# A change to a kernel

A Trainium2 kernel in Tile for eight cores. Each change is traced through the code before it is run; then its result is given, and at the end why.

## The inputs

The reference program's inputs, by name, type and shape, before any split over the cores:

~~~text
x: bfloat16 [2708, 512]
adj: bfloat16 [2708, 2708]
L1_gnn_Wks: bfloat16 [8, 512, 64]
L1_gnn_Wqs: bfloat16 [8, 512, 64]
L1_gnn_Wvs: bfloat16 [8, 512, 64]
L1_gnn_Wo: bfloat16 [8, 64, 512]
L2_gnn_W1: bfloat16 [512, 512]
L2_gnn_b1: bfloat16 [512]
L2_gnn_W3: bfloat16 [512, 512]
L2_gnn_b3: bfloat16 [512]
L2_gnn_Wf: bfloat16 [512, 512]
L2_gnn_bf: bfloat16 [512]
L3_gnn_W: bfloat16 [512, 512]
L3_gnn_b: bfloat16 [512]
~~~

## The kernel

This version passes the check below.

~~~python
from concourse import mybir
import concourse.bass as bass
from concourse.masks import make_identity
A = mybir.ActivationFunctionType
O = mybir.AluOpType
X = mybir.AxisListType
BF = mybir.dt.bfloat16
F32 = mybir.dt.float32
N = 2708
D = 512
P = 113
T3 = 3
R = 339
NC = 8
W2 = NC * R
G = NC * P
GRP = [list(range(8))]
ET = mybir.EngineType
SUM_MIN, SUM_MAX = 1e-30, 1e30
SYNC = mybir.DependencyInfo(mybir.DependencyClass.Sync, mybir.DependencyReason.DATA)
def input_shard_spec():
    return {}
def kernel(tc, ins, outs):
    with tc.sbuf_pool(name="sb", bufs=1) as sb, tc.psum_pool(name="ps", bufs=2) as pp:
        with tc.manual_schedule(engines={ET.PE, ET.Activation, ET.DVE, ET.Pool}):
            good, redo = body(tc, ins, outs, sb, pp)
        with tc.If(good < P):
            redo()
def body(tc, ins, outs, sb, pp):
    nc = tc.nc
    out = outs[0]
    x, adj = ins["x"], ins["adj"]
    pid_s = nc.sync.partition_id()
    start_s = nc.sync.snap((pid_s >> 1) * 677 + (pid_s % 2) * 338).with_bounds(min_val=0, max_val=N - R)
    pid_v = nc.vector.partition_id()
    xo = sb.tile([P, T3, D], BF, name="xo")
    adjn = sb.tile([P, T3, W2], BF, name="adjn", tag="big")
    nc.sync.dma_start(out=xo[:], in_=x[bass.ds(start_s, R), :].rearrange("(t p) f -> p t f", p=P))
    for t in range(T3):
        nc.gpsimd.memset(adjn[:, t, :].rearrange("p (k c) -> p k c", k=4)[:, :, R : R + 1], 0.0)
    for t in range(T3):
        rows = adj[bass.ds(start_s + t * P, P), :].rearrange("p (k c) -> p k c", k=4)
        dst = adjn[:, t, :].rearrange("p (k c) -> p k c", k=4)
        nc.sync.dma_start(out=dst[:, :, 0:R], in_=rows[:, :, 0:R])
        nc.sync.dma_start(out=dst[:, :, R + 1 : 2 * R], in_=rows[:, :, R : 2 * R - 1])
    ones = sb.tile([128, 512], BF, name="ones")
    nc.vector.memset(ones[:], 1.0)
    ident = sb.tile([128, 128], BF, name="ident")
    make_identity(nc, ident[:])
    mhalf = sb.tile([P, 8], F32, name="mhalf")
    nc.vector.memset(mhalf[:], -0.5)
    act0 = sb.tile([P, 8], F32, name="act0")
    nc.scalar.activation(act0[:], mhalf[:], A.Exp)
    def s_tile():
        return pp.tile([128, 2, 512], F32, name="s_ps", tag="s")
    def m_tile(k, shape=None, dt=F32):
        return pp.tile(shape or [128, 512], dt, name=f"m{k}_ps", tag=f"m{k}", bufs=1)
    def c_tile(shape=None, dt=F32):
        return pp.tile(shape or [128, 512], dt, name="c_ps", tag="c")
    warm = m_tile(0)
    def keep_warm(n, first=False):
        for i in range(n):
            nc.tensor.matmul(warm[:, 8:512], ones[:, 0:128], ones[:, 0:504], start=first and i == 0, stop=True, skip_group_check=True)
    keep_warm(14, True)
    h = sb.tile([P, T3, D], BF, name="h")
    mv = sb.tile([P, T3, 2], F32, name="mv")
    rstd = sb.tile([P, T3, 2], F32, name="rstd")
    def ln_stats(src, t):
        st = sb.tile([P, 6], F32, name="st", tag="st", bufs=3)
        nc.vector.bn_stats(st[:], src[:, t, :])
        nc.vector.bn_aggr(mv[:, t, :], st[:])
        nc.gpsimd.tensor_scalar(mv[:, t, 1:2], mv[:, t, 1:2], 1e-5, None, O.add)
        nc.gpsimd.tensor_tensor(rstd[:, t, 0:1], mv[:, t, 1:2], mhalf[:, 0:1], O.pow)
        nc.gpsimd.tensor_scalar(rstd[:, t, 1:2], mv[:, t, 0:1], rstd[:, t, 0:1], -1.0, O.mult, O.mult)
    def ln_act(src, t):
        return nc.scalar.activation(h[:, t, :], src[:, t, :], A.Relu, bias=rstd[:, t, 1:2], scale=rstd[:, t, 0:1])
    def send(cc, k, dst, src, repeat="R p f -> S p R f"):
        inc = cc.remote_dma_broadcast_einops(dst, src, remote_sem=cc.sems[k], repeat=repeat)
        cc.wait_inc(cc.sems[k], inc, acquire=[dst])
    g1 = sb.tile([P, NC, T3, D], BF, name="g1")
    g2 = sb.tile([P, NC, T3, 528], BF, name="g2")
    g2y = g2[:, :, :, 0:D]
    vall = g2[:].rearrange("p r t (j c) -> p r t j c", j=4)
    maskn = sb.tile([P, T3, W2], BF, name="maskn")
    incT = sb.tile([P, 24, T3, 114], BF, name="incT")
    adjT = sb.tile([P, 24, T3, 114], BF, name="adjT")
    cnt = sb.tile([P, T3], F32, name="cnt")
    sv = sb.tile([P, T3], F32, name="sv")
    rdeg0 = sb.tile([P, T3], F32, name="rdeg0")
    dsv = sb.tile([P, T3, P], BF, name="dsv")
    def count(t):
        nc.vector.tensor_scalar(maskn[:, t, :], adjn[:, t, :], 0.0, 0.0, O.is_gt, O.add, accum_out=cnt[:, t : t + 1])
        nc.gpsimd.tensor_scalar(sv[:, t : t + 1], cnt[:, t : t + 1], 1e-24, None, O.max)
        nc.gpsimd.tensor_tensor(sv[:, t : t + 1], sv[:, t : t + 1], mhalf[:, 0:1], O.pow)
        nc.vector.tensor_scalar(dsv[:, t, :], ident[:P, :P], sv[:, t : t + 1], None, O.mult)
    slots = {}
    def tr_evict(k, dstT, eng):
        q, g = k // 3, k % 3
        tl = slots[k]
        cp = nc.scalar.copy if eng == "A" else nc.vector.tensor_copy
        if k % 3 < 2:
            d = dstT[:, 8 * g : 8 * g + 8, q, 0:P].rearrange("p (a b) c -> p a b c", a=2)
            cp(d, tl[:P, :, 0 : 4 * P].rearrange("p a (b c) -> p a b c", b=4))
        else:
            for a in range(2):
                cp(dstT[:, 8 * g + 4 * a : 8 * g + 4 * a + 4, q, 0:P], tl[a][:P, 0 : 4 * P].rearrange("p (b c) -> p b c", b=4))
    def tr_mm(k, with_mask):
        q, g = k // 3, k % 3
        tl = slots[k]
        for i in range(8):
            c0 = (8 * g + i) * P
            bank = tl[:, i // 4, :] if k % 3 < 2 else tl[i // 4]
            o = bank[:P, (i % 4) * P : (i % 4 + 1) * P]
            if with_mask:
                nc.tensor.matmul(o, maskn[:, q, c0 : c0 + P], dsv[:, q, :], start=False, stop=True, skip_group_check=True)
            else:
                nc.tensor.matmul(o, adjn[:, q, c0 : c0 + P], ident[:P, :P], start=(i % 4 == 0), stop=True, skip_group_check=True)
    def tr_adj(k, eng):
        slots[k] = s_tile() if k % 3 < 2 else [c_tile(), c_tile()]
        tr_mm(k, False)
        tr_evict(k, adjT, eng)
    def tr_inc(k, eng):
        tr_mm(k, True)
        tr_evict(k, incT, eng)
    def degree(q):
        for m in range(24):
            nc.tensor.matmul(warm[:P, q : q + 1], incT[:, m, q, 0:P], ones[:P, 0:1], start=False, stop=(m == 23), skip_group_check=True)
        nc.vector.reciprocal(rdeg0[:, q : q + 1], warm[:P, q : q + 1])
    vx = sb.tile([P, T3, 4, 132], BF, name="vx")
    def startup(first_h):
        last = [first_h(0)]
        count(0)
        tr_adj(0, "A")
        tr_adj(1, "A")
        last.append(first_h(1))
        keep_warm(6)
        tr_inc(0, "D")
        tr_adj(2, "A")
        last.append(first_h(2))
        lasts.extend(last)
        count(1)
        nc.gpsimd.memset(vx[:], 1.0)
        tr_inc(1, "A")
        tr_adj(3, "A")
        tr_inc(2, "D")
        count(2)
        keep_warm(2)
        tr_adj(4, "A")
        tr_inc(3, "A")
        tr_adj(5, "D")
        degree(0)
    lasts = []
    with tc.collective(replica_groups=GRP, shared_outs=[g1[:]], sems=3) as cc:
        for t in range(T3):
            ln_stats(xo, t)
        def first_h(t):
            a = ln_act(xo, t)
            send(cc, t, g1[:, :, t, :], h[:, t, :])
            return a
        startup(first_h)
    def wdma(out_, in_, after):
        d = nc.sync.dma_start(out=out_, in_=in_)
        tc.add_manual_dep(d.ins, after.ins.name, SYNC, reason="loads behind the gathers")
    def load_wh(name, ap):
        w = sb.tile([128, 4, NC, 64], BF, name=name)
        for c in range(4):
            wdma(w[:, c], ap[:, c * 128 : (c + 1) * 128, :].rearrange("h p k -> p h k"), last_h)
        return w
    last_h = lasts[-1]
    wk = load_wh("wk", ins["L1_gnn_Wks"])
    wq = load_wh("wq", ins["L1_gnn_Wqs"])
    wv = load_wh("wv", ins["L1_gnn_Wvs"])
    def late_weights(after):
        bvec = sb.tile([128, 2, 4], BF, name="bvec")
        brow = sb.tile([1, 2, D], BF, name="brow")
        b13 = sb.tile([128, 2, 4], F32, name="b13")
        ws = []
        aps = (
            ("wo", ins["L1_gnn_Wo"].rearrange("h k f -> (h k) f")),
            ("w1", ins["L2_gnn_W1"]), ("w3", ins["L2_gnn_W3"]), ("wf", ins["L2_gnn_Wf"]), ("wl", ins["L3_gnn_W"]),
        )
        for i, (name, ap) in enumerate(aps):
            w = sb.tile([128, 4, D], BF, name=name)
            wdma(w[:], ap.rearrange("(c p) f -> p c f", p=128), after)
            ws.append(w)
            if i == 0:
                wdma(bvec[:, 0, :], ins["L2_gnn_b1"].rearrange("(c p) -> p c", p=128), after)
                wdma(bvec[:, 1, :], ins["L2_gnn_b3"].rearrange("(c p) -> p c", p=128), after)
                wdma(brow[:, 0, :], ins["L2_gnn_bf"].rearrange("(o f) -> o f", o=1), after)
                wdma(brow[:, 1, :], ins["L3_gnn_b"].rearrange("(o f) -> o f", o=1), after)
        return ws, bvec, brow, b13
    mrow = sb.tile([P, T3], F32, name="mrow")
    zrow = sb.tile([P, T3], F32, name="zrow")
    dm = sb.tile([P, T3, P], BF, name="dm")
    dz = sb.tile([P, T3, P], BF, name="dz")
    mb = sb.tile([128, R], BF, name="mb")
    zb = sb.tile([128, R], BF, name="zb")
    junk = g2[:].rearrange("p r t f -> p (r t f)")
    f0 = junk[:, 0 : W2 // 2]
    f1 = junk[:, W2 // 2 : W2 // 2 + 3 * (W2 // 4)].rearrange("p (t c) -> p t c", t=3)
    def tie_rows(part):
        hw = W2 // 4
        if part < 3:
            nc.vector.tensor_tensor(f0, adjn[:, part, 0 : W2 // 2], adjn[:, part, W2 // 2 :], O.max)
            nc.vector.tensor_tensor(f1[:, part, :], f0[:, 0:hw], f0[:, hw:], O.max)
        else:
            nc.vector.tensor_tensor(f1[:, :, 0:339], f1[:, :, 0:339], f1[:, :, 339:678], O.max)
            nc.vector.tensor_tensor(f1[:, :, 0:169], f1[:, :, 0:169], f1[:, :, 170:339], O.max)
            nc.vector.tensor_reduce(mrow[:], f1[:, :, 0:170], X.X, O.max)
            nc.vector.tensor_scalar(mrow[:], mrow[:], 1.0, None, O.max)
            nc.vector.tensor_scalar(zrow[:], mrow[:], 1.0, None, O.is_equal)
            for t in range(T3):
                nc.vector.tensor_scalar(dm[:, t, :], ident[:P, :P], mrow[:, t : t + 1], None, O.mult)
                nc.vector.tensor_scalar(dz[:, t, :], ident[:P, :P], zrow[:, t : t + 1], None, O.mult)
    def tie_bcast():
        pm = m_tile(0)
        for t in range(T3):
            nc.tensor.matmul(pm[:, t * P : (t + 1) * P], ones[:P, 0:128], dm[:, t, :], start=(t == 0), stop=True, skip_group_check=True)
        nc.vector.tensor_copy(mb[:], pm[:, :R])
        nc.vector.tensor_scalar(zb[:], mb[:], 1.0, None, O.is_equal)
    tT = maskn[:].rearrange("p t f -> p (t f)").rearrange("p (q t r c) -> p q t r c", q=3, t=3, r=8)
    adv = adjT[:].rearrange("p (r t) q c -> p r t q c", t=3)
    def tie_mask(q, t):
        nc.vector.tensor_tensor(
            tT[:, q, t], adv[:, :, t, q, 0:P], mb[:P, q * P : (q + 1) * P].unsqueeze(1).to_broadcast([P, 8, P]), O.is_equal
        )
        if t == q:
            flat = tT[:, q, q].rearrange("p r c -> p (r c)")
            blk = flat[:, bass.ds(nc.vector.snap(pid_v * P), P)]
            nc.vector.tensor_tensor(blk, blk, dz[:, q, :], O.max)
    x1 = sb.tile([P, T3, D], F32, name="x1")
    kT = sb.tile([128, T3, 4, P], BF, name="kT")
    qT = sb.tile([128, T3, 4, P], BF, name="qT")
    kall = sb.tile([128, T3, 4, G], BF, name="kall", tag="big")
    def rows_T(src, k):
        pt = m_tile(k, [128, 4, 256], BF)
        hT = sb.tile([128, 4, P], BF, name="hT", tag="hT", bufs=2)
        for c in range(4):
            nc.tensor.matmul(pt[:, c, 0:P], src[:, c * 128 : (c + 1) * 128], ident[:P, :P], is_transpose=True, start=True, stop=True)
        nc.vector.tensor_copy(hT[:], pt[:, :, 0:P])
        return hT
    def l0_part(ps, q, a, b):
        for i in range(a, b):
            t, r = i // 8, i % 8
            nc.tensor.matmul(ps[:P, :], incT[:, r * 3 + t, q, 0:P], g1[:, r, t, :], start=(i == 0), stop=(i == 23))
    x1_keep = nc.dram_tensor("x1_keep", [P, T3, D], F32).ap()
    def l0_fin(ps, q):
        nc.vector.scalar_tensor_tensor(x1[:, q, :], ps[:P, :], rdeg0[:, q : q + 1], xo[:, q, :], O.mult, O.add)
        nc.sync.dma_start(out=x1_keep[:, q, :], in_=x1[:, q, :])
        ln_stats(x1, q)
    def proj_T(w, hT, k, done):
        pk = m_tile(k)
        for j in range(4):
            for c in range(4):
                nc.tensor.matmul(
                    pk[:, j * P : (j + 1) * P], w[:, c, 2 * j : 2 * j + 2, :].rearrange("p h k -> p (h k)"), hT[:, c, :],
                    start=(c == 0 and j == 0), stop=(c == 3), skip_group_check=True,
                )
            if j == 1:
                yield
        done(pk[:, 0 : 4 * P].rearrange("p (j q) -> p j q", j=4))
        yield
    def project(cc, q, ks, with_z=True):
        hT = rows_T(h[:, q, :], ks[0])
        yield
        def k_done(pk):
            (nc.vector.tensor_copy if q else nc.scalar.copy)(kT[:, q], pk)
            send(cc, 2 * q, kall[:, q].rearrange("p j (r c) -> p j r c", r=8), kT[:, q], "R p j f -> S p j R f")
        yield from proj_T(wk, hT, ks[1], k_done)
        pv = m_tile(ks[2])
        for c in range(4):
            nc.tensor.matmul(pv[:P, :], hT[:, c, :], wv[:, c].rearrange("p h k -> p (h k)"), start=(c == 0), stop=(c == 3))
            if c == 1:
                yield
        nc.vector.tensor_copy(
            vx[:, q, :, 0:130].rearrange("p j (h k) -> p j h k", h=2)[:, :, :, 0:64],
            pv[:P, :].rearrange("p (j h k) -> p j h k", j=4, h=2),
        )
        send(cc, 2 * q + 1, g2[:, :, q, :], vx[:, q].rearrange("p j c -> p (j c)"))
        yield
        def q_done(pq):
            if not with_z:
                nc.vector.tensor_copy(qT[:, q], pq)
                return
            nc.vector.tensor_tensor(qT[:, q], pq, zb[:, q * P : (q + 1) * P].unsqueeze(1).to_broadcast([128, 4, P]), O.mult)
        yield from proj_T(wq, hT, ks[3], q_done)
    def run(g, n):
        for _ in range(n):
            next(g)
    NE = 5
    HW = 4 * P
    em = [sb.tile([P, 2 * HW + 16], BF, name=f"em{i}") for i in range(NE)]
    for i in range(NE):
        nc.gpsimd.memset(em[i][:, 2 * HW :], 0.0)
    units = [(q, t, j, hf) for q in range(T3) for t in range(T3) for j in range(4) for hf in range(2)]
    sps, accs = {}, {}
    def qk(u):
        if u >= len(units):
            return
        q, t, j, hf = units[u]
        sp = sps[u] = s_tile()
        for i in range(4):
            r = hf * 4 + i
            for hh in range(2):
                nc.tensor.matmul(
                    sp[:P, hh, i * P : (i + 1) * P],
                    kall[hh * 64 : hh * 64 + 64, t, j, r * P : (r + 1) * P], qT[hh * 64 : hh * 64 + 64, q, j, :],
                    start=(i == 0), stop=True, skip_group_check=True,
                )
    def soft(u):
        q, t, j, hf = units[u]
        e = sb.tile([P, 2, HW], BF, name="e", tag="e", bufs=3)
        m = em[u % NE]
        a = nc.scalar.activation(e[:], sps.pop(u)[:P, :, 0:HW], A.Exp, scale=0.125)
        mask = tT[:, q, t, hf * 4 : hf * 4 + 4, :].rearrange("p r c -> p (r c)").unsqueeze(1).to_broadcast([P, 2, HW])
        nc.vector.tensor_tensor(m[:, 0 : 2 * HW].rearrange("p (a b) -> p a b", a=2), e[:], mask, O.mult)
        return a
    def av(u):
        q, t, j, hf = units[u]
        if q not in accs:
            accs[q] = [c_tile(), c_tile()]
        for hh in range(2):
            a = accs[q][(2 * j + hh) // 4]
            col = ((2 * j + hh) % 4) * 65
            for i in range(4):
                nc.tensor.matmul(
                    a[:, col : col + 65], em[u % NE][:, hh * HW + i * P : hh * HW + i * P + 128], vall[:, hf * 4 + i, t, j, hh * 65 : hh * 65 + 65],
                    start=(t == 0 and col == 0 and hf == 0 and i == 0), stop=(t == 2 and hf == 1 and i == 3), skip_group_check=True,
                )
    rec = sb.tile([P, T3, NC], F32, name="rec")
    def attn_out(cc, q, on_act):
        oq = sb.tile([P, NC, 64], BF, name="oq", tag="oq", bufs=1)
        for i in range(2):
            v = accs[q][i][:P, 0:260].rearrange("p (h k) -> p h k", h=4)
            r = rec[:, q, 4 * i : 4 * i + 4]
            nc.vector.reciprocal(r, v[:, :, 64])
            nc.vector.tensor_tensor(oq[:, 4 * i : 4 * i + 4], v[:, :, 0:64], r.unsqueeze(2).to_broadcast([P, 4, 64]), O.mult)
        yield
        yield
        oT = rows_T(oq[:].rearrange("p h k -> p (h k)"), 0)
        yield
        yield
        po = m_tile(1)
        for j in range(4):
            nc.tensor.matmul(po[:P, :], oT[:, j, :], wo[:, j, :], start=(j == 0), stop=(j == 3))
            if j == 1:
                yield
        yield
        nc.vector.tensor_tensor(x1[:, q, :], po[:P, :], x1[:, q, :], O.add)
        yield
        yield
        ln_stats(x1, q)
        yield
        yield
        if on_act:
            ln_act(x1, q)
        else:
            hp = sb.tile([P, D], BF, name="hp", tag="hp", bufs=1)
            nc.vector.tensor_scalar(hp[:], x1[:, q, :], rstd[:, q, 0:1], rstd[:, q, 1:2], O.mult, O.add)
            yield
            nc.vector.tensor_scalar(h[:, q, :], hp[:], 0.0, None, O.max)
        if cc is not None:
            send(cc, q, g1[:, :, q, :], h[:, q, :])
    def step(u):
        a = soft(u)
        qk(u + 2)
        if u > 0:
            av(u - 1)
        return a
    acc0 = m_tile(1)
    tr_inc(4, "A")
    l0_part(acc0, 0, 0, 4)
    tie_rows(0)
    tr_adj(6, "A")
    l0_part(acc0, 0, 4, 8)
    tr_inc(5, "D")
    tr_adj(7, "A")
    l0_part(acc0, 0, 8, 12)
    degree(1)
    tie_rows(1)
    tr_inc(6, "A")
    tr_adj(8, "A")
    l0_part(acc0, 0, 12, 18)
    tr_inc(7, "D")
    l0_part(acc0, 0, 18, 24)
    tr_inc(8, "A")
    l0_fin(acc0, 0)
    tie_rows(2)
    tie_rows(3)
    acc1 = c_tile()
    l0_part(acc1, 1, 0, 8)
    degree(2)
    l0_part(acc1, 1, 8, 11)
    ln_act(x1, 0)
    with tc.collective(replica_groups=GRP, shared_outs=[kall[:], g2[:]], sems=6) as cc:
        pr0 = project(cc, 0, (1, 0, 1, 0))
        run(pr0, 1)
        l0_part(acc1, 1, 11, 14)
        run(pr0, 2)
        l0_part(acc1, 1, 14, 16)
        run(pr0, 2)
        l0_part(acc1, 1, 16, 18)
        tie_bcast()
        l0_part(acc1, 1, 18, 20)
        run(pr0, 2)
        l0_part(acc1, 1, 20, 24)
        l0_fin(acc1, 1)
        tie_mask(0, 0)
        acc2 = m_tile(1)
        l0_part(acc2, 2, 0, 16)
        tie_mask(0, 1)
        ln_act(x1, 1)
        pr1 = project(cc, 1, (0, 0, 0, 0))
        run(pr1, 1)
        l0_part(acc2, 2, 16, 18)
        run(pr1, 2)
        l0_part(acc2, 2, 18, 21)
        run(pr1, 2)
        l0_part(acc2, 2, 21, 24)
        tie_mask(0, 2)
        l0_fin(acc2, 2)
        qk(0)
        qk(1)
        pr2 = project(cc, 2, (0, 1, 0, 1))
        for u in range(12):
            a = step(u)
            if u == 4:
                ln_act(x1, 2)
            if u >= 5 and u < 10:
                run(pr2, 1)
            if u >= 10:
                run(pr1, 1)
    with tc.collective(replica_groups=GRP, shared_outs=[g1[:]], sems=3) as cc:
        hooks = []
        for u in range(12, len(units)):
            a = step(u)
            if u == 16:
                (wo, w1, w3, wf, wl), bvec, brow, b13 = late_weights(a)
            if u % 24 == 0:
                hooks.append(attn_out(cc, u // 24 - 1, False))
            for g in hooks:
                next(g, None)
            if u in (41, 43):
                run(pr2, 1)
            if u in (15, 17, 19, 37, 39, 45):
                k = (15, 17, 19, 37, 39, 45).index(u)
                tie_mask(1 + k // 3, k % 3)
            if u == 47:
                nc.vector.tensor_copy(b13[:], bvec[:])
        av(len(units) - 1)
        for _ in attn_out(cc, 2, True):
            pass
    ORDER = [(0, 0), (1, 0), (2, 0), (0, 1), (0, 2), (1, 1), (1, 2), (2, 1), (2, 2)]
    def agg(gsrc, aT, chain, pre=()):
        p2 = [s_tile(), s_tile()]
        tgt = [p2[0][:, 0, :], p2[0][:, 1, :], p2[1][:, 0, :], p2[1][:, 1, :]]
        live = list(pre)
        for q, t in ORDER:
            for half in range(2):
                for r in range(4 * half, 4 * half + 4):
                    for f in range(4):
                        nc.tensor.matmul(
                            tgt[f][:, q * P : (q + 1) * P], gsrc[:, r, t, f * 128 : (f + 1) * 128], aT[:, r * 3 + t, q, 0:P],
                            start=(q == 0 and t == 0 and r == 0), stop=(t == 2 and r == 7), skip_group_check=True,
                        )
                for g in live:
                    next(g, None)
            if t == 2:
                live.append(chain(q, [tg[:, q * P : (q + 1) * P] for tg in tgt], [b[:, :, q * P : (q + 1) * P] for b in p2]))
                next(live[-1])
        for _ in range(12):
            for g in live:
                next(g, None)
    def ev4(tgt, bias=None, pair=None):
        g = sb.tile([128, 4, P], BF, name="gT", tag="gT", bufs=2)
        if bias is None:
            nc.vector.tensor_copy(g[:, 0:2, :], pair[0])
            nc.scalar.copy(g[:, 2:4, :], pair[1])
            return g
        for f in range(4):
            if f % 2:
                nc.scalar.activation(g[:, f, :], tgt[f], A.Relu, bias=b13[:, bias, f : f + 1])
            else:
                nc.vector.tensor_scalar(g[:, f, :], tgt[f], b13[:, bias, f : f + 1], 0.0, O.add, O.max)
        return g
    def rows_mm(g, w, k, extra=()):
        py = m_tile(k)
        for c in range(4):
            nc.tensor.matmul(py[:P, :], g[:, c, :], w[:, c, :], start=(c == 0), stop=(c == 3 and not extra))
        for i, (l, r) in enumerate(extra):
            nc.tensor.matmul(py[:P, :], l, r, start=False, stop=(i == len(extra) - 1))
        return py[:P, :]
    ccol = sb.tile([P, 25], F32, name="ccol")
    call = sb.tile([P, NC, 25], F32, name="call")
    safe = sb.tile([P, 2, T3 * NC], F32, name="safe")
    safeb = sb.tile([P, 1], BF, name="safeb")
    nsafe = sb.tile([1, 1], mybir.dt.int32, name="nsafe")
    csum = sb.tile([P, 24], F32, name="csum")
    rdeg = sb.tile([P, T3], F32, name="rdeg")
    flg = sb.tile([P, 2], F32, name="flg")
    dup = sb.tile([P, 1], F32, name="dup")
    bb = sb.tile([P, D], BF, name="bb")
    cdr = sb.tile([P, T3], F32, name="cdr")
    nc.gpsimd.memset(flg[:, 0:1], 0.0)
    nc.gpsimd.memset(flg[:, 1:2], -1.0)
    def mask_step(i):
        for m in range(3 * i, 3 * i + 3):
            nc.vector.tensor_scalar(incT[:, m, :, 0:P], adjT[:, m, :, 0:P], 0.0, 0.0, O.not_equal, O.add, accum_out=ccol[:, m : m + 1])
    rsum = maskn[:, 0:2, :].rearrange("p t f -> p (t f)")[:, 0 : 12 * R]
    def degrees():
        for i in range(8):
            mask_step(i)
            yield
        nc.vector.tensor_copy(dup[:], flg[:, bass.ds(nc.vector.snap(pid_v % 2), 1)])
        nc.vector.scalar_tensor_tensor(ccol[:, 0:24], incT[:, :, 0, 0], dup[:], ccol[:, 0:24], O.mult, O.add)
        flat = rec[:].rearrange("p q h -> p (q h)")
        nc.vector.tensor_scalar(safe[:, 0, :], flat, SUM_MIN, None, O.is_ge)
        nc.vector.tensor_scalar(safe[:, 1, :], flat, SUM_MAX, None, O.is_le)
        nc.vector.tensor_reduce(ccol[:, 24:25], safe[:].rearrange("p a b -> p (a b)"), X.X, O.min)
        t1 = rsum[:].rearrange("p (m c) -> p m c", m=12)
        for i in range(4):
            nc.vector.tensor_tensor(t1[:, 3 * i : 3 * i + 3].rearrange("p m (q c) -> p m q c", q=3), incT[:, 3 * i : 3 * i + 3, :, 0:P], incT[:, 12 + 3 * i : 15 + 3 * i, :, 0:P], O.add)
            if i % 2:
                yield
        nc.vector.tensor_tensor(t1[:, 0:6], t1[:, 0:6], t1[:, 6:12], O.add)
        yield
        nc.vector.tensor_tensor(t1[:, 0:3], t1[:, 0:3], t1[:, 3:6], O.add)
        nc.vector.tensor_tensor(t1[:, 0], t1[:, 0], t1[:, 1], O.add)
        nc.vector.tensor_tensor(t1[:, 0], t1[:, 0], t1[:, 2], O.add)
        yield
    def phase1(pre=()):
        with tc.collective(replica_groups=GRP, shared_outs=[g2[:]], sems=3) as cc:
            def conv1(q, tgt, pair):
                g = ev4(tgt, pair=pair)
                yield
                ph = c_tile()
                for f in range(4):
                    for c in range(4):
                        nc.tensor.matmul(ph[:, f * P : (f + 1) * P], w1[:, c, f * 128 : (f + 1) * 128], g[:, c, :], start=(c == 0 and f == 0), stop=(c == 3), skip_group_check=True)
                hr = ev4([ph[:, f * P : (f + 1) * P] for f in range(4)], 0)
                yield
                py = rows_mm(hr, w3, q % 2)
                nc.scalar.copy(h[:, q, :], py)
                send(cc, q, g2[:, :, q, 0:D], h[:, q, :])
            agg(g1, adjT, conv1, pre)
    phase1([degrees()])
    def phase2(first):
        outs_ = [g1[:], call[:]] if first else [g1[:]]
        with tc.collective(replica_groups=GRP, shared_outs=outs_, sems=4 if first else 3) as cc:
            def conv2(q, tgt, pair):
                g = ev4(tgt, 1)
                yield
                py = rows_mm(g, wf, q % 2, [(ones[0:1, :P], brow[:, 0, :])])
                th = sb.tile([P, D], F32, name="th", tag="th", bufs=1)
                nc.scalar.activation(th[:], py, A.Tanh)
                nc.vector.tensor_tensor(x1[:, q, :], x1[:, q, :], th[:], O.add)
                ln_stats(x1, q)
                yield
                yield
                yield
                ln_act(x1, q)
                send(cc, q, g1[:, :, q, :], h[:, q, :])
            if first:
                send(cc, 3, call[:], ccol[:])
            agg(g2y, adjT, conv2)
    phase2(True)
    ov = out[:, :].rearrange("(k c) f -> c k f", k=4)
    def scales():
        own = sb.tile([P, T3], F32, name="own")
        pr = c_tile()
        nc.tensor.matmul(pr[:P, :], ones[0:1, :P], brow[:, 1, :], start=True, stop=True)
        nc.vector.tensor_copy(bb[:], pr[:P, :])
        yield
        pr = c_tile()
        for q in range(T3):
            nc.tensor.matmul(pr[:P, q : q + 1], rsum[:, q * P : (q + 1) * P], ones[:P, 0:1], start=(q == 0), stop=True, skip_group_check=True)
        yield
        nc.vector.tensor_reduce(csum[:], call[:, :, 0:24].rearrange("p r m -> p m r"), X.X, O.add)
        yield
        nc.vector.memset(own[:], 0.0)
        nc.vector.tensor_scalar(own[0:1, 0:1], dup[0:1, :], -1.0, None, O.mult)
        nc.vector.tensor_tensor(rdeg[:], csum[:, bass.ds(nc.vector.snap(pid_v * 3), 3)], own[:], O.add)
        nc.vector.reciprocal(rdeg[:], rdeg[:])
        yield
        nc.vector.tensor_tensor(cdr[:], pr[:P, 0:T3], rdeg[:], O.mult)
        nc.vector.tensor_reduce(safeb[:], call[:, :, 24], X.X, O.min)
        yield
        pn = m_tile(0)
        nc.tensor.matmul(pn[0:1, 0:1], safeb[:], ones[:P, 0:1], start=True, stop=True)
        yield
        nc.vector.tensor_copy(nsafe[:], pn[0:1, 0:1])
        for q in range(T3):
            yield
            nc.vector.scalar_tensor_tensor(x1[:, q, :], bb[:], cdr[:, q : q + 1], x1[:, q, :], O.mult, O.add)
    def add_bias():
        for q in range(T3):
            nc.vector.scalar_tensor_tensor(x1[:, q, :], bb[:], cdr[:, q : q + 1], x1[:, q, :], O.mult, O.add)
            yield
    def phase3(pre):
        with tc.collective(replica_groups=GRP, shared_outs=[g2[:]], sems=3) as cc:
            def final(q, tgt, pair):
                g = ev4(tgt, pair=pair)
                yield
                py = rows_mm(g, wl, q % 2)
                nc.vector.scalar_tensor_tensor(h[:, q, :], py, rdeg[:, q : q + 1], x1[:, q, :], O.mult, O.add)
                send(cc, q, g2[:, :, q, 0:D], h[:, q, :])
                nc.sync.dma_start(out=ov[q * P : (q + 1) * P], in_=g2[:, 0:8:2, q, 0:D])
                lo = 1 if q == 0 else 0
                (nc.scalar if q == 2 else nc.sync).dma_start(out=ov[338 + q * P + lo : 338 + (q + 1) * P], in_=g2[lo:, 1:8:2, q, 0:D])
            agg(g1, incT, final, [pre])
    phase3(scales())
    good = nc.values_load(nsafe[0:1, 0:1], min_val=0, max_val=P)
    def redo():
        nc.sync.dma_start(out=x1[:], in_=x1_keep[:])
        with tc.collective(replica_groups=GRP, shared_outs=[kall[:], g2[:]], sems=6) as cc:
            for q in range(T3):
                ln_stats(x1, q)
                ln_act(x1, q)
                for _ in project(cc, q, (0, 1, 0, 1), with_z=False):
                    pass
        adq, ex = maskn[:, 0, :], maskn[:, 1, :]
        exT = maskn[:, 2, :].rearrange("p (m c) -> p m c", m=24)
        scr = g1[:].rearrange("p r t f -> p (r t f)").bitcast(F32)
        bias, sc = scr[:, 0:W2], scr[:, W2 : 2 * W2]
        mx = sb.tile([P, 2], F32, name="mx")
        for q in range(T3):
            rows = adj[bass.ds(start_s + q * P, P), :].rearrange("p (k c) -> p k c", k=4)
            dst = adq.rearrange("p (k c) -> p k c", k=4)
            nc.gpsimd.memset(dst[:, :, R : R + 1], 0.0)
            nc.sync.dma_start(out=dst[:, :, 0:R], in_=rows[:, :, 0:R])
            nc.sync.dma_start(out=dst[:, :, R + 1 : 2 * R], in_=rows[:, :, R : 2 * R - 1])
            blk = adq[:, bass.ds(nc.vector.snap(pid_v * R + q * P), P)]
            nc.vector.tensor_tensor(blk, blk, ident[:P, :P], O.max)
            nc.vector.tensor_scalar(bias, adq, -1.0, 1e16, O.add, O.mult)
            accs[q] = [c_tile(), c_tile()]
            for hd in range(NC):
                j, hh = hd // 2, hd % 2
                for t in range(T3):
                    sp = s_tile()
                    for a in range(2):
                        nc.tensor.matmul(
                            sp[:P, a, 0:HW], qT[hh * 64 : hh * 64 + 64, q, j, :], kall[hh * 64 : hh * 64 + 64, t, j, a * HW : (a + 1) * HW],
                            start=True, stop=True,
                        )
                    for a in range(2):
                        v4 = [z.rearrange("p (r t c) -> p r t c", r=8, t=3)[:, 4 * a : 4 * a + 4, t, :] for z in (sc, bias)]
                        nc.vector.scalar_tensor_tensor(v4[0], sp[:P, a, 0:HW].rearrange("p (r c) -> p r c", r=4), 0.125, v4[1], O.mult, O.add)
                nc.vector.tensor_reduce(mx[:, 0:1], sc, X.X, O.max)
                nc.vector.tensor_scalar(mx[:, 1:2], mx[:, 0:1], -1.0, None, O.mult)
                nc.scalar.activation(ex, sc, A.Exp, bias=mx[:, 1:2])
                for g in range(3):
                    pt = m_tile(g % 2, [128, 8, 128], BF)
                    for i in range(8):
                        m = 8 * g + i
                        nc.tensor.matmul(pt[:P, i, 0:P], ex[:, m * P : (m + 1) * P], ident[:P, :P], is_transpose=True, start=True, stop=True)
                    nc.vector.tensor_copy(exT[:, 8 * g : 8 * g + 8, :], pt[:P, :, 0:P])
                col = (hd % 4) * 65
                for m in range(24):
                    nc.tensor.matmul(
                        accs[q][hd // 4][:P, col : col + 65], exT[:, m, :], vall[:, m // 3, m % 3, j, hh * 65 : hh * 65 + 65],
                        start=(hd % 4 == 0 and m == 0), stop=(m == 23), skip_group_check=True,
                    )
            for _ in attn_out(None, q, True):
                pass
        with tc.collective(replica_groups=GRP, shared_outs=[g1[:]], sems=3) as cc:
            for q in range(T3):
                send(cc, q, g1[:, :, q, :], h[:, q, :])
        phase1()
        phase2(False)
        phase3(add_bias())
    return good, redo
~~~

## The check

Each version is built for the chip and then run in the instruction-level simulator with its race detector on. The run must end, and the outputs must be finite and agree with the reference within bounds. A version can fail by a data race, a semaphore race, a deadlock, NaN or inf, wrong values, a read of memory that it has not written, or a refusal by the build. The simulator fills memory that was never written with NaN and refuses most reads of bytes that still belong to an earlier tile. Tile gives a tile its slot at its first write; tiles of one tag take their slots in the order in which the code first writes them, while other ready work may be reordered; a deadlock over slots is found when the kernel is built.

## Change 1, to the kernel above

~~~diff
--- before.py
+++ after.py
@@ -93,6 +93,8 @@
         nc.gpsimd.tensor_scalar(sv[:, t : t + 1], cnt[:, t : t + 1], 1e-24, None, O.max)
         nc.gpsimd.tensor_tensor(sv[:, t : t + 1], sv[:, t : t + 1], mhalf[:, 0:1], O.pow)
         nc.vector.tensor_scalar(dsv[:, t, :], ident[:P, :P], sv[:, t : t + 1], None, O.mult)
+    junk = g2[:].rearrange("p r t f -> p (r t f)")
+    jact = junk[:, 6000 : 6000 + W2]
     slots = {}
     def tr_evict(k, dstT, eng):
         q, g = k // 3, k % 3
@@ -122,6 +124,13 @@
     def tr_inc(k, eng):
         tr_mm(k, True)
         tr_evict(k, incT, eng)
+    rs = sb.tile([P, T3], F32, name="rs")
+    svb = sb.tile([P, T3], BF, name="svb")
+    def row_sum(t):
+        nc.gpsimd.tensor_scalar(svb[:, t : t + 1], sv[:, t : t + 1], 1.0, None, O.mult)
+        nc.gpsimd.tensor_scalar(sv[:, t : t + 1], svb[:, t : t + 1], 1.0, None, O.mult)
+        nc.scalar.activation(jact, adjn[:, t, :], A.Copy, accum_out=rs[:, t : t + 1])
+        nc.gpsimd.tensor_scalar(rdeg0[:, t : t + 1], cnt[:, t : t + 1], sv[:, t : t + 1], rs[:, t : t + 1], O.mult, O.add)
     def degree(q):
         for m in range(24):
             nc.tensor.matmul(warm[:P, q : q + 1], incT[:, m, q, 0:P], ones[:P, 0:1], start=False, stop=(m == 23), skip_group_check=True)
@@ -195,7 +204,6 @@
     dz = sb.tile([P, T3, P], BF, name="dz")
     mb = sb.tile([128, R], BF, name="mb")
     zb = sb.tile([128, R], BF, name="zb")
-    junk = g2[:].rearrange("p r t f -> p (r t f)")
     f0 = junk[:, 0 : W2 // 2]
     f1 = junk[:, W2 // 2 : W2 // 2 + 3 * (W2 // 4)].rearrange("p (t c) -> p t c", t=3)
     def tie_rows(part):
@@ -335,23 +343,27 @@
             r = rec[:, q, 4 * i : 4 * i + 4]
             nc.vector.reciprocal(r, v[:, :, 64])
             nc.vector.tensor_tensor(oq[:, 4 * i : 4 * i + 4], v[:, :, 0:64], r.unsqueeze(2).to_broadcast([P, 4, 64]), O.mult)
-        yield
-        yield
+        spread = 0 if on_act else 1
+        yield
+        for _ in range(spread):
+            yield
         oT = rows_T(oq[:].rearrange("p h k -> p (h k)"), 0)
         yield
-        yield
+        for _ in range(spread):
+            yield
         po = m_tile(1)
         for j in range(4):
             nc.tensor.matmul(po[:P, :], oT[:, j, :], wo[:, j, :], start=(j == 0), stop=(j == 3))
-            if j == 1:
-                yield
-        yield
+            if j == 1 and spread:
+                yield
+        for _ in range(spread):
+            yield
         nc.vector.tensor_tensor(x1[:, q, :], po[:P, :], x1[:, q, :], O.add)
-        yield
-        yield
+        for _ in range(2 * spread):
+            yield
         ln_stats(x1, q)
-        yield
-        yield
+        for _ in range(2 * spread):
+            yield
         if on_act:
             ln_act(x1, q)
         else:
@@ -367,6 +379,39 @@
         if u > 0:
             av(u - 1)
         return a
+    ORDER = [(0, 0), (1, 0), (2, 0), (0, 1), (0, 2), (1, 1), (1, 2), (2, 1), (2, 2)]
+    HEAD = 4
+    class Agg:
+        def __init__(self, gsrc, aT, live):
+            self.gsrc, self.aT, self.live = gsrc, aT, live
+            self.p2 = [s_tile(), s_tile()]
+            self.tgt = [self.p2[0][:, 0, :], self.p2[0][:, 1, :], self.p2[1][:, 0, :], self.p2[1][:, 1, :]]
+            self.blocks(ORDER[:HEAD], None)
+        def rest(self, chain, pre=()):
+            self.live = list(pre)
+            self.blocks(ORDER[HEAD:], chain)
+            return self.live
+        def blocks(self, order, chain):
+            for q, t in order:
+                for half in range(2):
+                    for r in range(4 * half, 4 * half + 4):
+                        for f in range(4):
+                            nc.tensor.matmul(
+                                self.tgt[f][:, q * P : (q + 1) * P], self.gsrc[:, r, t, f * 128 : (f + 1) * 128], self.aT[:, r * 3 + t, q, 0:P],
+                                start=(q == 0 and t == 0 and r == 0), stop=(t == 2 and r == 7), skip_group_check=True,
+                            )
+                    for g in self.live:
+                        next(g, None)
+                if t == 2:
+                    cut_ = slice(q * P, (q + 1) * P)
+                    self.live.append(chain(q, [tg[:, cut_] for tg in self.tgt], [b[:, :, cut_] for b in self.p2]))
+                    next(self.live[-1])
+            if chain is None:
+                drain(self.live)
+    def drain(live):
+        for _ in range(12):
+            for g in live:
+                next(g, None)
     acc0 = m_tile(1)
     tr_inc(4, "A")
     l0_part(acc0, 0, 0, 4)
@@ -376,7 +421,6 @@
     tr_inc(5, "D")
     tr_adj(7, "A")
     l0_part(acc0, 0, 8, 12)
-    degree(1)
     tie_rows(1)
     tr_inc(6, "A")
     tr_adj(8, "A")
@@ -384,14 +428,16 @@
     tr_inc(7, "D")
     l0_part(acc0, 0, 18, 24)
     tr_inc(8, "A")
+    row_sum(1)
     l0_fin(acc0, 0)
     tie_rows(2)
     tie_rows(3)
     acc1 = c_tile()
     l0_part(acc1, 1, 0, 8)
-    degree(2)
     l0_part(acc1, 1, 8, 11)
     ln_act(x1, 0)
+    row_sum(2)
+    nc.vector.reciprocal(rdeg0[:, 1:3], rdeg0[:, 1:3])
     with tc.collective(replica_groups=GRP, shared_outs=[kall[:], g2[:]], sems=6) as cc:
         pr0 = project(cc, 0, (1, 0, 1, 0))
         run(pr0, 1)
@@ -448,29 +494,9 @@
             if u == 47:
                 nc.vector.tensor_copy(b13[:], bvec[:])
         av(len(units) - 1)
-        for _ in attn_out(cc, 2, True):
-            pass
-    ORDER = [(0, 0), (1, 0), (2, 0), (0, 1), (0, 2), (1, 1), (1, 2), (2, 1), (2, 2)]
-    def agg(gsrc, aT, chain, pre=()):
-        p2 = [s_tile(), s_tile()]
-        tgt = [p2[0][:, 0, :], p2[0][:, 1, :], p2[1][:, 0, :], p2[1][:, 1, :]]
-        live = list(pre)
-        for q, t in ORDER:
-            for half in range(2):
-                for r in range(4 * half, 4 * half + 4):
-                    for f in range(4):
-                        nc.tensor.matmul(
-                            tgt[f][:, q * P : (q + 1) * P], gsrc[:, r, t, f * 128 : (f + 1) * 128], aT[:, r * 3 + t, q, 0:P],
-                            start=(q == 0 and t == 0 and r == 0), stop=(t == 2 and r == 7), skip_group_check=True,
-                        )
-                for g in live:
-                    next(g, None)
-            if t == 2:
-                live.append(chain(q, [tg[:, q * P : (q + 1) * P] for tg in tgt], [b[:, :, q * P : (q + 1) * P] for b in p2]))
-                next(live[-1])
-        for _ in range(12):
-            for g in live:
-                next(g, None)
+        last = attn_out(cc, 2, True)
+        next(last)
+        ag = Agg(g1, adjT, [last])
     def ev4(tgt, bias=None, pair=None):
         g = sb.tile([128, 4, P], BF, name="gT", tag="gT", bufs=2)
         if bias is None:
@@ -485,11 +511,12 @@
         return g
     def rows_mm(g, w, k, extra=()):
         py = m_tile(k)
+        n = w.shape[2]
         for c in range(4):
-            nc.tensor.matmul(py[:P, :], g[:, c, :], w[:, c, :], start=(c == 0), stop=(c == 3 and not extra))
+            nc.tensor.matmul(py[:P, 0:n], g[:, c, :], w[:, c, :], start=(c == 0), stop=(c == 3 and not extra))
         for i, (l, r) in enumerate(extra):
-            nc.tensor.matmul(py[:P, :], l, r, start=False, stop=(i == len(extra) - 1))
-        return py[:P, :]
+            nc.tensor.matmul(py[:P, 0:n], l, r, start=False, stop=(i == len(extra) - 1))
+        return py[:P, 0:n]
     ccol = sb.tile([P, 25], F32, name="ccol")
     call = sb.tile([P, NC, 25], F32, name="call")
     safe = sb.tile([P, 2, T3 * NC], F32, name="safe")
@@ -528,7 +555,7 @@
         nc.vector.tensor_tensor(t1[:, 0], t1[:, 0], t1[:, 1], O.add)
         nc.vector.tensor_tensor(t1[:, 0], t1[:, 0], t1[:, 2], O.add)
         yield
-    def phase1(pre=()):
+    def phase1(ag, pre=()):
         with tc.collective(replica_groups=GRP, shared_outs=[g2[:]], sems=3) as cc:
             def conv1(q, tgt, pair):
                 g = ev4(tgt, pair=pair)
@@ -542,9 +569,9 @@
                 py = rows_mm(hr, w3, q % 2)
                 nc.scalar.copy(h[:, q, :], py)
                 send(cc, q, g2[:, :, q, 0:D], h[:, q, :])
-            agg(g1, adjT, conv1, pre)
-    phase1([degrees()])
-    def phase2(first):
+            return Agg(g2y, adjT, ag.rest(conv1, pre))
+    ag = phase1(ag, [degrees()])
+    def phase2(ag, first):
         outs_ = [g1[:], call[:]] if first else [g1[:]]
         with tc.collective(replica_groups=GRP, shared_outs=outs_, sems=4 if first else 3) as cc:
             def conv2(q, tgt, pair):
@@ -558,12 +585,13 @@
                 yield
                 yield
                 yield
+                yield
                 ln_act(x1, q)
                 send(cc, q, g1[:, :, q, :], h[:, q, :])
             if first:
                 send(cc, 3, call[:], ccol[:])
-            agg(g2y, adjT, conv2)
-    phase2(True)
+            return Agg(g1, incT, ag.rest(conv2))
+    ag = phase2(ag, True)
     ov = out[:, :].rearrange("(k c) f -> c k f", k=4)
     def scales():
         own = sb.tile([P, T3], F32, name="own")
@@ -596,19 +624,21 @@
         for q in range(T3):
             nc.vector.scalar_tensor_tensor(x1[:, q, :], bb[:], cdr[:, q : q + 1], x1[:, q, :], O.mult, O.add)
             yield
-    def phase3(pre):
-        with tc.collective(replica_groups=GRP, shared_outs=[g2[:]], sems=3) as cc:
+    def phase3(ag, pre):
+        with tc.collective(replica_groups=GRP, shared_outs=[g2[:]], sems=4) as cc:
             def final(q, tgt, pair):
                 g = ev4(tgt, pair=pair)
                 yield
-                py = rows_mm(g, wl, q % 2)
-                nc.vector.scalar_tensor_tensor(h[:, q, :], py, rdeg[:, q : q + 1], x1[:, q, :], O.mult, O.add)
-                send(cc, q, g2[:, :, q, 0:D], h[:, q, :])
-                nc.sync.dma_start(out=ov[q * P : (q + 1) * P], in_=g2[:, 0:8:2, q, 0:D])
-                lo = 1 if q == 0 else 0
-                (nc.scalar if q == 2 else nc.sync).dma_start(out=ov[338 + q * P + lo : 338 + (q + 1) * P], in_=g2[lo:, 1:8:2, q, 0:D])
-            agg(g1, incT, final, [pre])
-    phase3(scales())
+                for hf in range(2 if q == 2 else 1):
+                    cols = slice(hf * 256, hf * 256 + 256) if q == 2 else slice(0, D)
+                    py = rows_mm(g, wl[:, :, cols], (q + hf) % 2)
+                    nc.vector.scalar_tensor_tensor(h[:, q, cols], py, rdeg[:, q : q + 1], x1[:, q, cols], O.mult, O.add)
+                    send(cc, q + hf, g2[:, :, q, cols], h[:, q, cols])
+                    nc.sync.dma_start(out=ov[q * P : (q + 1) * P, :, cols], in_=g2[:, 0:8:2, q, cols])
+                    lo = 1 if q == 0 else 0
+                    (nc.scalar if q == 2 else nc.sync).dma_start(out=ov[338 + q * P + lo : 338 + (q + 1) * P, :, cols], in_=g2[lo:, 1:8:2, q, cols])
+            drain(ag.rest(final, [pre]))
+    phase3(ag, scales())
     good = nc.values_load(nsafe[0:1, 0:1], min_val=0, max_val=P)
     def redo():
         nc.sync.dma_start(out=x1[:], in_=x1_keep[:])
@@ -665,7 +695,7 @@
         with tc.collective(replica_groups=GRP, shared_outs=[g1[:]], sems=3) as cc:
             for q in range(T3):
                 send(cc, q, g1[:, :, q, :], h[:, q, :])
-        phase1()
-        phase2(False)
-        phase3(add_bias())
+        ag = phase1(Agg(g1, adjT, []))
+        ag = phase2(ag, False)
+        phase3(ag, add_bias())
     return good, redo
~~~

### Trace

1. Hunks in order.
 - `junk` moves up; `jact = junk[:, 6000 : 6000 + W2]` is a new view of g2.
 - `rs`, `svb` and `row_sum` are new: Pool and ACT write sv, svb, rs, jact and rdeg0.
 - `attn_out` takes its yields from `spread`.
 - `agg` becomes class `Agg`: the constructor runs `ORDER[:4]`, `rest` runs `ORDER[4:]`, and `drain` is separate. PSUM tag s is used.
 - `degree(1)` and `degree(2)` go; `row_sum(1)`, `row_sum(2)` and one reciprocal of `rdeg0[:, 1:3]` come.
 - The last `attn_out` is advanced inside an `Agg` on g1.
 - `rows_mm` takes its width from w.
 - phase1, phase2 and phase3 receive an `Agg`; the first two return the next one. conv2 has one more yield.
 - phase3 has 4 sems, and its tile 2 is split into two 256-column halves.
 - redo builds its own `Agg`.

2. Does jact collide with the tie scratch? f0 covers elements 0 to 1356 of junk, and f1 covers 1356 to 1356 + 3*678 = 3390. jact covers 6000 to 8712. g2 holds 8*3*528 = 12672 elements, so all fit and are disjoint. Both `row_sum` calls are traced before `shared_outs=[kall[:], g2[:]]` opens, so these local accesses precede that collective, as the tie accesses do.

3. Does adjn still exist for `row_sum(2)`? adjn and kall share tag "big" with one slot. The last adjn read is now `nc.scalar.activation(jact, adjn[:, t, :], ...)` with t = 2, traced before `shared_outs=[kall[:], g2[:]]` opens, so kall takes the slot after that reader.

4. Is the new degree the same number? incT holds adj transposed plus mask times sv, so `degree` summed adj + cnt*sv over 24 blocks. `row_sum` forms `cnt * sv + rs`, with sv rounded through bf16 as dsv was. The separator column is zeroed by memset. Only the bf16 rounding of the incT sums differs. `rdeg0[:, 0:1]` still comes from `degree(0)` in startup, and columns 1:3 are inverted before `l0_fin(acc1, 1)`. The Pool operands are all SBUF, and the ACT accumulator output is F32. The removed `degree` calls took PE reads of incT and DVE reads of warm with them; warm then ends at `degree(0)`, before the next m0 tile.

5. The tail of attention: `next(last)` emits oq and rec for q = 2. In the `Agg` head, the first half's `next` emits `rows_T`, and the second emits po, the add, the stats, `ln_act` and `send(cc, 2, ...)`. The head blocks are (0,0), (1,0), (2,0), (0,1), so only t = 0 and 1 of g1 are read, and both sends were traced in the earlier hooks. The tile-2 send does not depend on a later PE step.

6. Do the s slots deadlock when one `Agg` follows another? Tag s has 2 buffers and each `Agg` takes both. `Agg(g2y, adjT, ag.rest(conv1, pre))` evaluates `rest` first. `next(self.live[-1])` after (2,2) has already emitted ev4, the last reader of the old pair, so the new first write has its releasing readers ahead of it.

7. Are the sends traced before the head reads in phase1? The rest order is (0,2), (1,1), (1,2), (2,1), (2,2). chain 0 starts after (0,2) and sends in the second half of (1,1). chain 1 starts after (1,2) and sends in the second half of (2,1). The new head reads g2 t = 0 and 1 only; chain 2 sends during its first block. No read precedes its acquire.

8. `degrees()` has 8 + 2 + 1 + 1 = 12 yields. `rest` gives 10 nexts, and the following head gives 8 more because the live list is passed on. It ends inside phase1, so ccol and the masked incT are ready for phase2's send and `Agg(g1, incT, ...)`.

9. conv2 needs 5 nexts after its first to send. chain 0 starts after (0,2) and gets 2 + 2 + 2 in (1,1), (1,2), (2,1), so it sends in (2,1). chain 1 starts after (1,2) and gets 2 in (2,1) and 2 in (2,2), then its fifth in the first half of the next head's (0,0). That send is traced before block (0,1), which reads t = 1. chain 2 sends in the first half of (2,0), and t = 2 is not in the head. This closes.

10. Is `scales()` still ahead of `final`? In the old code it was advanced by 5 blocks, 10 nexts, before `final(0)` was created. Now `phase3(ag, scales())` hands over a fresh generator, and `self.live = list(pre)` starts it at (0,2). The nexts of `scales`:
 - next 1: bb
 - next 2: the pr matmuls
 - next 3: csum
 - next 4: own, then `nc.vector.tensor_tensor(rdeg[:], ...)` and its reciprocal
 - next 5: cdr and safeb
 - next 6: pn
 - next 7: nsafe
 - nexts 8, 9 and 10: the bias added to x1 for q = 0, 1, 2

11. Run by hand: block (0,2) gives nexts 1 and 2. `final(0)` is appended and runs ev4 to its yield. In block (1,1), half 0, the list is [scales, final0]. scales takes next 3, csum only. final0 then takes its second next: `rows_mm`, then `scalar_tensor_tensor(h[:, q, cols], py, rdeg[:, q : q + 1], x1[:, q, cols], ...)` with q = 0. rdeg's first write is traced at next 4, in half 1.

12. Can anything else have filled rdeg? `rdeg = sb.tile([P, T3], F32, name="rdeg")` has its own tag, and the only writes in the text are the two in `scales`. The schedule is manual for DVE and both instructions are on it, so the reader is issued first. Even in dependency order, a read traced first cannot be made to wait for a later write. x1[:, 0, :] is also taken without its bias, since next 8 comes later still. `final(1)`, advanced in (2,1) half 0, meets scales at next 7, after rdeg, but before x1's bias for q = 1 at next 9.

13. The column split in phase3: wl[:, :, cols] has width 256, sems 0 to 3 match sems=4, and the m tags alternate (0, 1, 0, 1). These operands are legal.

14. Weighing: the early rdeg read is certain on every schedule. It precedes the missing bias in effect, which alone would give wrong finite values. NaN would follow from the same read, but the first thing met is a read of bytes nobody has written. The forecast is that the version fails at `final(0)` in phase3 by reading unwritten rdeg.

Verdict before the run: it reads memory that it has not written, or goes out of bounds (chance of passing: 3 in 100).

### Result

The version read memory that it had not written, or went out of bounds.

~~~text
concourse.bass_interp.WorkerFailure: Worker process crashed during simulation: 1 (exit code 1), 2 (exit code 1), 3 (exit code 1), 4 (exit code 1), 5 (exit code 1), 7 (exit code 1), 8 (exit code 1)
Worker 1 raised RuntimeError: Attempt to read data for sbuf tensor rdeg_2445 (id: 152) accessed memory that's uninitialized
(The other workers' errors are in this exception's `raised`, and on stderr.)
~~~

## Trying a fix

Step 11 found it: `rdeg_2445` (id 152) on worker 1 is the `rdeg` that `final(0)` reads early; step 12 adds the missing x1 bias. `scales()` must finish before phase3; the last head offers eight nexts plus `drain`, after each `ln_act(x1, q)`, keeping the overlap.

~~~diff
--- before.py
+++ after.py
@@ -572,5 +572,5 @@
             return Agg(g2y, adjT, ag.rest(conv1, pre))
     ag = phase1(ag, [degrees()])
-    def phase2(ag, first):
+    def phase2(ag, first, pre=()):
         outs_ = [g1[:], call[:]] if first else [g1[:]]
         with tc.collective(replica_groups=GRP, shared_outs=outs_, sems=4 if first else 3) as cc:
@@ -591,6 +591,5 @@
             if first:
                 send(cc, 3, call[:], ccol[:])
-            return Agg(g1, incT, ag.rest(conv2))
-    ag = phase2(ag, True)
+            return Agg(g1, incT, ag.rest(conv2) + list(pre))
     ov = out[:, :].rearrange("(k c) f -> c k f", k=4)
     def scales():
@@ -625,5 +624,5 @@
             nc.vector.scalar_tensor_tensor(x1[:, q, :], bb[:], cdr[:, q : q + 1], x1[:, q, :], O.mult, O.add)
             yield
-    def phase3(ag, pre):
+    def phase3(ag, pre=()):
         with tc.collective(replica_groups=GRP, shared_outs=[g2[:]], sems=4) as cc:
             def final(q, tgt, pair):
@@ -638,6 +637,7 @@
                     lo = 1 if q == 0 else 0
                     (nc.scalar if q == 2 else nc.sync).dma_start(out=ov[338 + q * P + lo : 338 + (q + 1) * P, :, cols], in_=g2[lo:, 1:8:2, q, cols])
-            drain(ag.rest(final, [pre]))
-    phase3(ag, scales())
+            drain(ag.rest(final, pre))
+    ag = phase2(ag, True, [scales()])
+    phase3(ag)
     good = nc.values_load(nsafe[0:1, 0:1], min_val=0, max_val=P)
     def redo():
@@ -698,4 +698,4 @@
         ag = phase1(Agg(g1, adjT, []))
         ag = phase2(ag, False)
-        phase3(ag, add_bias())
+        phase3(ag, [add_bias()])
     return good, redo
~~~

`scales()` gets eight nexts in the head and the rest in `drain`, so rdeg and all three biases precede `final(0)`. The first bias falls in (0,1) half 1, after conv2(2) runs `ln_act` in (2,0) half 0. `call` is sent before it is read, and tags c and m0 have earlier readers only. The remaining risk is a fault that the stop hid, such as the split tile 2 or the bounds; it looks small. Chance of passing: 87 in 100.

The patched version passed the check.

The run confirms that the early read is gone; it does not test the x1 bias order alone, and the patched version was not run on a chip. Two wordings are off: nexts 1 to 4 of `scales()` are emitted before `ln_act(x1, 2)`, and only nexts 5 and later follow "each `ln_act(x1, q)`"; and "must finish before phase3" is too strong, since in the first kernel `scales()` finished inside phase3, ahead of `final(0)`. This cures the fault. `scales()` still alternates with the four blocks of the head, but no longer with the blocks that phase3 runs, so "keeping the overlap" holds only for the head. By the code, exhausting `pre` before `ag.rest(final, pre)` would also mend it; that was not run.

## Why change 1 failed

The deciding order can be read from the code: `manual_schedule` names DVE, so DVE instructions issue in emission order, and a read emitted first has no earlier write to wait for. Before the change, `agg` ran five blocks, so ten nexts, ahead of `final(0)`. After it, only one block, so two nexts, came ahead, and `final(0)` read `rdeg` after next 3, while next 4 writes it.

A chip would be harmed (not run): the Trainium skill gives VectorE a strict FIFO queue, so the read issues before the write and scales tile 0 by stale bytes.

The trace in hindsight. The forecast was right, and by the real cause. Steps 10 and 11 decided it, with the count of nexts, and they hold.

The second fault of step 12, `x1` tiles 0 and 1 read without their bias, is absent from the patched version, where all three adds of `scales()` are emitted before phase3. The message stops before that effect, so the failing run does not show it.

To carry over. When a loop that advances side generators is split so that part of it runs in an earlier phase, recount how many nexts each generator gets before the first chain that reads its results.
